# A change to a kernel

A Trainium2 kernel in raw Bass. Each change is traced through the code before it is run; then its result is given, and at the end why.

## The inputs

From the reference program:

~~~python
kernel_name = 'mk_decoder_preln_d4_seqx_r8_a1d446'
~~~

The reference program's inputs, by name, type and shape:

~~~text
x: float32 [8, 256, 128]
ctx_1024: float32 [8, 256, 128]
mask_BxS_ik0: int32 [8, 256]
mask_Bx1xSxS2_ff0: float32 [8, 1, 256, 256]
L0_attn_wq: float32 [128, 128]
L0_attn_wk: float32 [128, 128]
L0_attn_wv: float32 [128, 128]
L0_attn_wo: float32 [128, 128]
L0_attn_norm1_w: float32 [128]
L0_attn_norm2_w: float32 [128]
L0_attn_w1: float32 [512, 128]
L0_attn_w2: float32 [128, 512]
L0_attn_w3: float32 [512, 128]
L0_xattn_Wq: float32 [128, 128]
L0_xattn_bq: float32 [128]
L0_xattn_Wk: float32 [128, 128]
L0_xattn_bk: float32 [128]
L0_xattn_Wv: float32 [128, 128]
L0_xattn_bv: float32 [128]
L0_xattn_Wo: float32 [128, 128]
L0_xattn_bo: float32 [128]
L0_ffn_router_w: float32 [8, 128]
L0_ffn_router_b: float32 [8]
L0_ffn_temperature: float32 [1]
L0_ffn_wg: float32 [8, 128, 256]
L0_ffn_wp: float32 [8, 128, 256]
L0_ffn_wo: float32 [8, 256, 128]
L1_attn_qkv_w: float32 [384, 128]
L1_attn_qkv_b: float32 [384]
L1_attn_proj_w: float32 [128, 128]
L1_attn_proj_b: float32 [128]
L1_xattn_wq: float32 [128, 128]
L1_xattn_wk: float32 [128, 128]
L1_xattn_wv: float32 [128, 128]
L1_xattn_wo: float32 [128, 128]
L1_xattn_bq: float32 [128]
L1_xattn_bk: float32 [128]
L1_xattn_bv: float32 [128]
L1_xattn_bo: float32 [128]
L1_ffn_w_gate: float32 [512, 128]
L1_ffn_w_up: float32 [512, 128]
L1_ffn_w_down: float32 [128, 512]
L2_attn_Wqkv: float32 [384, 128]
L2_attn_bqkv: float32 [384]
L2_attn_gq: float32 [128]
L2_attn_gk: float32 [128]
L2_attn_Wout: float32 [128, 128]
L2_attn_bout: float32 [128]
L2_attn_gout: float32 [128]
L2_xattn_Wq: float32 [128, 1024]
L2_xattn_bq: float32 [1024]
L2_xattn_Wk: float32 [128, 1024]
L2_xattn_bk: float32 [1024]
L2_xattn_Wv: float32 [128, 1024]
L2_xattn_bv: float32 [1024]
L2_xattn_Wo: float32 [1024, 128]
L2_xattn_bo: float32 [128]
L2_ffn_gate_w: float32 [128, 8]
L2_ffn_gate_b: float32 [8]
L2_ffn_w1: float32 [8, 128, 256]
L2_ffn_b1: float32 [8, 256]
L2_ffn_w2: float32 [8, 128, 256]
L2_ffn_b2: float32 [8, 256]
L2_ffn_wg: float32 [8, 256, 256]
L2_ffn_bg: float32 [8, 256]
L2_ffn_w3: float32 [8, 256, 128]
L2_ffn_b3: float32 [8, 128]
L3_attn_qkv_w: float32 [384, 128]
L3_attn_proj_w: float32 [128, 128]
L3_attn_proj_b: float32 [128]
L3_xattn_Wq: float32 [128, 128]
L3_xattn_bq: float32 [128]
L3_xattn_Wk: float32 [128, 128]
L3_xattn_bk: float32 [128]
L3_xattn_Wv: float32 [128, 128]
L3_xattn_bv: float32 [128]
L3_xattn_Wo: float32 [128, 128]
L3_xattn_bo: float32 [128]
L3_ffn_w1: float32 [512, 128]
L3_ffn_b1: float32 [512]
L3_ffn_w2: float32 [128, 512]
L3_ffn_b2: float32 [128]
~~~

## The kernel

This version passes the check below. Parts that the changes do not touch are left out, as marked.

~~~python
import itertools
from contextlib import ExitStack, contextmanager
import numpy as np
import concourse.bass as bass
from concourse import mybir
P = 128
SEQS, SEQ, D = 8, 256, 128
TILES = SEQS * SEQ // P
PT = 4
PAIR = PT * P
PAIRS = TILES // PT
HEADS, HD = 16, 8
GROUPS = 4
Q_PARTS, K_PARTS = (0, 0, 1, 1, 0, 2), (0, 1, 0, 1, 2, 0)
# ... lines 15 to 26 left out
class Link:
    def __init__(self, eng, sem):
        self.eng, self.sem, self.n = eng, sem, 0
    def tick(self, ins):
        self.n += 1
        ins.then_inc(self.sem, 1)
        return self.n
    def upto(self, n):
        self.eng.wait_ge(self.sem, n)
    def settle(self):
        self.eng.wait_ge(self.sem, self.n)
# ... lines 38 to 40 left out
class Core:
    def __init__(self, nc, ctx, layout, ks):
        self.nc, self.layout, self.ks = nc, layout, ks
        sb = lambda name, shape, dt=F32: ctx.enter_context(nc.sbuf_tensor(name, shape, dt))
        self.x = sb("x", [P, TILES * D])
        self.ctxT = sb("ctxT", [P, TILES * P])
# ... lines 47 to 51 left out
        self.mv = sb("mv", [P, TILES, 2])
        self.rstd = sb("rstd", [P, TILES])
# ... lines 54 to 63 stand in the diff
        names = [f"{n}_{b}" for n in ("w_loaded", "x_loaded") for b in range(BUFS)] + ["y_stored_0", "y_stored_1"]
        names += [f"row_{t}" for t in range(TILES)]
        self.routed = {n: ctx.enter_context(nc.semaphore(n)) for n in names}
# ... lines 67 to 70 left out
        self.sems, self.ctx = {}, ctx
        self.ident = self.c("ident")
    def c(self, name):
        o, n = self.layout["const"][name]
        return self.const[:, o:o + n]
    def psb(self, bank):
        return self.ps[:, bank, 0:256].bitcast(BF16)
    def sem(self, name):
        if name not in self.sems:
            self.sems[name] = self.held.enter_context(self.nc.semaphore(name))
        return self.sems[name]
# ... lines 82 to 105 left out
def load_weights(C, eng, k, packed):
    w = C.layout[SUBLAYERS[k]]["_width"]
    h = w // 2
    for a, b in ((0, h), (h, w)):
        eng.dma_start(C.region(k)[:, a:b], packed[SUBLAYERS[k]][:, a:b]).then_inc(C.weights_loaded[k], 16)
def start_sublayer(C, k, ks, packed, setup=None):
# ... lines 112 to 140 left out
    moments(v, L, C, [C.xt(i, t) for t in range(PT)])
# ... lines 142 to 159 left out
def centre_pair(v, C, m, xn, ready):
    for t in range(PT):
        n = m * PT + t
        v.tensor_scalar(xn[:, t, :], C.x[:, n * D:(n + 1) * D], C.mv[:, n, 0:1], C.rstd[:, n:n + 1],
                        ALU.subtract, ALU.mult).then_inc(ready, 1)
# ... lines 165 to 184 left out
class Place:
    def __init__(self, tau, window, jobs):
        self.tau, self.jobs = tau, jobs
        self.n, self.t = divmod(tau, window)
    def job(self, t, ahead):
        m = self.n + ahead
        return m if self.t == t and 0 <= m < self.jobs else None
def attend8(C, k, ks, packed, *, cross, rope=False, causal=False, boundary=None, inner=None):
    nc, w, ps, S = C.nc, C.weights(k), C.ps, C.sem
    kk, V, maxs = C.keys, C.values, C.maxs
    GP, WINDOW = HEADS // 2, HEADS
    SLOTS = PAIRS * WINDOW
# ... lines 197 to 203 stand in the diff
        xn = sb("xn", [P, TILES if rope else PT, D])
        hn = sb("hn", [P, PT, D]) if rope else xn
        hT = sb("hT", [P, PAIR])
# ... lines 207 to 213 stand in the diff
        sums = sb("sums", [P, 2, 2, 4])
        att = sb("att", [P, 2 * PT, D])
# ... lines 216 to 226 left out
            idx = sb("idx", [P, PAIR])
        half = [slice(64 * j, 64 * j + 64) for j in range(2)]
# ... lines 229 to 243 stand in the diff
                at = ks.index(k)
                if at + 1 < len(ks):
                    load_weights(C, sp, ks[at + 1], packed)
                if boundary is not None:
# ... lines 248 to 255 stand in the diff
                def beside_maximum(p):
                    if 0 < p.tau <= SLOTS:
                        g.wait_ge(S("maxs_ready"), p.tau)
                def rotate(m, n):
# ... lines 260 to 286 stand in the diff
                for p in places:
                    for stage, t, ahead, n in stages:
                        m = p.job(t, ahead)
# ... lines 290 to 292 left out
                    if boundary is not None:
                        for b in range(2):
                            for kt in range(2):
                                m = p.job(4 + 2 * b + kt, 1)
                                if m is not None:
                                    if b == kt == 0:
                                        g.wait_ge(S("ranks_ready"), 2 * (m + 1))
                                        if m >= 2:
                                            g.wait_ge(S("p_ready"), WINDOW * (m - 1))
# ... lines 302 to 312 left out
                    else:
                        m = p.job(10, -1)
                        if m is not None:
                            g.wait_ge(S("added"), m + 1)
# ... lines 317 to 320 left out
            def _(v):
# ... lines 322 to 350 left out
                def prepare(m):
# ... lines 352 to 356 left out
                    one = mv[:, m % 2, :, :]
# ... lines 358 to 360 left out
                    first, second, shift = (rstd[:, m % 2, n, :] for n in range(3))
# ... lines 362 to 385 left out
                def add_max(s):
                    m, b, gp = slot(s)
                    v.wait_ge(S("maxT_ready"), s + 1)
                    qh = qs[:, m % 2, gp, b * SEQ:(b + 1) * SEQ]
                    v.tensor_tensor(qh, qh, C.psb(BANK_T)[:, 0:SEQ], ALU.add).then_inc(S("max_in_q"), 1)
                def turned(n, col):
                    return ps[:, BANK_T, SEQ:2 * SEQ].rearrange("p (t j e) -> p t j e", t=2, e=32)[:, :, :, col]
                def invert(g):
                    v.wait_ge(S("pv_turned"), g + 1)
                    return L.tick(v.reciprocal(sums[:, g % 2, :, :], turned(g, HD)))
                def normalise(g, inverted):
                    m, b, h0 = g // (2 * GROUPS), g // GROUPS % 2, (g % GROUPS) * 4 * HD
                    if m >= 2:
                        v.wait_ge(S("attT_ps"), m - 1)
                    t0 = m % 2 * PT + 2 * b
                    dst = att[:, t0:t0 + 2, h0:h0 + 4 * HD].rearrange("p t (j d) -> p t j d", d=HD)
# ... lines 402 to 416 stand in the diff
                        maximum(s)
# ... lines 418 to 430 left out
                    if 0 <= s < SLOTS:
                        v.wait_ge(S("m_used"), s + 1)
# ... lines 433 to 446 stand in the diff
                        if m is not None:
# ... lines 448 to 450 left out
                            bv = w("bv").rearrange("p (h d) -> p h d", d=HD)
                            v.tensor_tensor(V[:, m % 2 * PT:(m % 2 + 1) * PT, :, 0:HD],
                                            ps[:, BANK_B, :].rearrange("p (t h d) -> p t h d", t=PT, d=HD),
                                            bcast(bv, 1, [P, PT, HEADS, HD]), ALU.add).then_inc(S("v_ready"), 1)
                    m = p.job(9, -1)
                    if m is not None:
                        v.wait_ge(S("out_ready"), m + 1)
                        if inner is not None:
                            v.tensor_tensor(inner[:, m * PAIR:(m + 1) * PAIR],
                                            xn[:, m * PT:(m + 1) * PT, :].rearrange("p t d -> p (t d)"),
                                            ps[:, BANK_B, :], ALU.add).then_inc(S("added"), 1)
                        else:
                            v.wait_ge(S("bo_added"), m + 1)
                            v.tensor_tensor(xp(m), xp(m), ps[:, BANK_B, :], ALU.add).then_inc(S("added"), 1)
                    if p.t in ((3,) if rope else (3, 12)):
                        for _ in side:
                            pass
                v.wait_ge(S("added"), PAIRS)
# ... lines 469 to 474 stand in the diff
                    if s >= RING:
                        a.wait_ge(S("pv_ready"), (s - RING) // 2 + 1)
                    if causal:
                        a.activation(probs[:, s % RING, :, 0, :], ps[:, BANK_P:BANK_P + 2, 0:SEQ], ACT.Exp,
                                     scale=HD ** -0.5)
                        a.activation(probs[:, s % RING, :, 1, P:SEQ], ps[:, BANK_P:BANK_P + 2, SEQ + P:2 * SEQ],
                                     ACT.Exp, scale=HD ** -0.5).then_inc(S("probs_ready"), 1)
# ... lines 482 to 485 left out
                def centre(m):
                    a.wait_ge(S("rstd_ready"), m + 1)
                    for t in range(PT):
                        ins = a.activation(xn[:, (m * PT if rope else 0) + t, :],
                                           C.x[:, m * PAIR + t * D:m * PAIR + (t + 1) * D], ACT.Identity,
                                           bias=rstd[:, m % 2, 2, t:t + 1], scale=rstd[:, m % 2, 0, t:t + 1])
# ... lines 492 to 500 left out
                for p in places:
# ... lines 502 to 505 left out
                    if not odd and 0 <= g < SLOTS // 2:
# ... lines 507 to 509 left out
                        a.activation(pv[:, g % 2, :], ps[:, BANK_V, 0:SEQ], ACT.Copy).then_inc(S("pv_copied"), 1)
                    for gp in range(GP):
                        t = Q_LAY + gp + 1
                        m = p.job(t % WINDOW, 1 - t // WINDOW)
                        if m is not None:
# ... lines 515 to 532 stand in the diff
                                a.wait_ge(S("pv_ready"), 2 * GROUPS * (m - 1))
                            a.activation(V[:, m % 2 * PT:(m % 2 + 1) * PT, :, 0:HD],
# ... lines 535 to 541 stand in the diff
                            centre(m)
                        m = p.job(6, 1)
                        if m is not None:
                            a.wait_ge(S("xnT_ps"), m + 1)
                            a.activation(hT[:, :], ps[:, BANK_A, :], ACT.Copy).then_inc(S("hT_ready"), 1)
                        for n, t, ahead, bank, bias in ((0, 8, 1, BANK_A, "bq"), (1, 11, 2, BANK_B, "bk")):
                            m = p.job(t, ahead)
                            if m is not None:
# ... lines 550 to 576 stand in the diff
                        pe.wait_ge(S("m_used"), s)
                    if causal:
                        for qt in range(2):
                            for j in range(2):
                                c = qt * SEQ + qt * P
                                pe.matmul(ps[:, BANK_M + j, c:c + P], maskT[:, 0, :], C.identb[:, :],
# ... lines 583 to 604 left out
                def prob_scores(s):
                    m, b, gp = slot(s)
# ... lines 607 to 647 left out
                def turn_values(s, g):
# ... lines 649 to 652 left out
                    pe.wait_ge(S("pv_copied"), g + 1)
                    for t in range(2):
# ... lines 655 to 668 stand in the diff
                                           w("wv"), start=True, stop=True)
# ... lines 670 to 693 stand in the diff
                            pe.wait_ge(S("hT_ready"), m + 1)
                            yield project(m, BANK_A, "wq", hT[:, :], "q_proj")
                        m = p.job(10, 2)
                        if m is not None:
                            if m:
                                pe.wait_ge(S("v_ready"), m)
                            if m >= 3:
                                pe.wait_ge(S("added"), m - 2)
                            yield project(m, BANK_B, "wk", kvT(m), "k_proj")
                    m = p.job(6, -1)
                    if m is not None:
                        pe.wait_ge(S("normalised"), 2 * GROUPS * (m + 1))
                        if m + 2 < PAIRS:
                            pe.wait_ge(S("v_ready"), m + 3)
                        for t in range(PT):
                            mm = pe.transpose(ps[:, BANK_B, t * P:(t + 1) * P], att[:, m % 2 * PT + t, :], C.ident)
                        yield mm.then_inc(S("attT_ps"), 1)
                    m = p.job(8, -1)
                    if m is not None:
                        pe.wait_ge(S("attT_ready"), m + 1)
                        for t in range(PT):
                            mm = pe.matmul(ps[:, BANK_B, t * P:(t + 1) * P], attT[:, t * P:(t + 1) * P], w("wo"),
                                           start=True, stop=True)
                        yield mm.then_inc(S("out_ready"), 1)
                    for gp in range(GP):
                        t = Q_LAY + gp
                        m = p.job(t % WINDOW, 1 - t // WINDOW)
                        if m is not None:
                            if gp == 0:
                                pe.wait_ge(S("q_parts"), m + 1)
                                pe.wait_ge(S("v_ready"), m + 1)
                                if m >= 2:
                                    pe.wait_ge(S("added"), m - 1)
                                if not rope:
# ... lines 728 to 744 stand in the diff
                        turn_values(s, g)
                    if 0 <= s - 1 < SLOTS:
# ... lines 747 to 751 left out
                    else:
                        next(side, None)
# ... lines 754 to 759 stand in the diff
def swiglu(C, k, y):
    nc, w, ps = C.nc, C.weights(k), C.ps
    FT = 4
    PHASES, LAG = 6, 3
    with ExitStack() as ctx:
        sb = lambda name, shape, dt=F32: ctx.enter_context(nc.sbuf_tensor(f"swiglu_{name}", shape, dt))
        hn = sb("hn", [P, 2, PT, D])
        hT = sb("hT", [P, 2, PAIR])
# ... lines 768 to 770 left out
        sem = lambda m: lambda name: C.sem(f"{name}_{m}")
        with C.turn() as block:
            @block.vector
            def _(v):
# ... lines 775 to 785 left out
                def pair(m):
# ... lines 787 to 789 left out
                    if m >= 2:
                        v.wait_ge(sem(m - 2)("added"), 1)
# ... lines 792 to 808 left out
                    v.tensor_tensor(xs, xs, ps[:, B + 1, :], ALU.add).then_inc(S("added"), 1)
                weave([pair(m) for m in range(PAIRS)], PHASES, LAG)
                v.wait_ge(sem(PAIRS - 1)("added"), 1)
# ... lines 812 to 817 left out
                        a.wait_ge(sem(m - 2)("added"), 1)
# ... lines 819 to 833 left out
            def _(pe):
                def pair(m):
# ... lines 836 to 839 left out
                        pe.wait_ge(sem(m - 2)("added"), 1)
# ... lines 841 to 846 left out
                    for h in range(2):
                        for f in (2 * h, 2 * h + 1):
                            if f >= 2:
                                pe.wait_ge(S("gated_ready"), f - 1)
                            bank = B + 2 * (f % 2)
# ... lines 852 to 865 left out
def choose_two(v, L, C, g, sel, top, n, tmp):
    m, c, cm = tmp
    first = bcast(C.c("first"), 1, [P, n, 8])
# ... lines 869 to 881 left out
class Sorting:
    def __init__(self, C, name, nth, experts, sb):
        self.C, self.nth, self.experts = C, nth, experts
# ... lines 885 to 889 left out
        self.before = sb("before", [P, P])
# ... lines 891 to 899 left out
        self.slot = sb("slot", [P, G])
# ... lines 901 to 906 left out
        self.table = sb("table", [P, HALVES * SLICES], I32)
        self.wt = sb("wt", [P, BUFS, self.lay["_width"]])
# ... lines 909 to 911 left out
    def part(self, j, name):
# ... lines 913 to 920 left out
    def constants(self, g):
        C, E, ready = self.C, 8, self.C.sem("constants")
        first = C.c("first")
# ... lines 924 to 931 left out
        S, n, ps = self.C.sem, TILES * 8, self.C.ps
# ... lines 933 to 941 left out
        C, S, E, G = self.C, self.C.sem, 8, 2 * TILES
        n, W, ps = TILES * E, HALVES * SLICES, self.C.ps
# ... lines 944 to 986 left out
        C, S = self.C, self.C.sem
# ... lines 988 to 991 left out
        S, G, W, ps = self.C.sem, 2 * TILES, HALVES * SLICES, self.C.ps
# ... lines 993 to 1001 left out
        C, S = self.C, self.C.sem
# ... lines 1003 to 1027 left out
        C, S = self.C, self.C.sem
# ... lines 1029 to 1033 left out
        C, S = self.C, self.C.sem
# ... lines 1035 to 1041 left out
        C, S = self.C, self.C.sem
# ... lines 1043 to 1065 left out
    S = C.sem
    for n in range(TILES):
        pe.wait_ge(S("xn_odd" if n % 2 else "xn_even"), n // 2 + 1)
        mm = pe.transpose(C.ps[:, n // PT, (n % PT) * P:(n % PT + 1) * P], xn[:, n, :], C.ident)
# ... lines 1070 to 1084 left out
        self.C, self.nth = C, nth
    def fetch(self, g, m):
        C = self.C
# ... lines 1088 to 1096 left out
        C = self.C
# ... lines 1098 to 1103 left out
        C = self.C
# ... lines 1105 to 1114 left out
def sinkhorn_moe(C, k, ks, packed):
    nc, w, ps = C.nc, C.weights(k), C.ps
    E, FT, ROUNDS, N = 8, 2, 3, SLICE
    LOGITS, RANKS, TABLE = 7, 6, 5
    with ExitStack() as ctx:
        sb = lambda name, shape, dt=F32: ctx.enter_context(nc.sbuf_tensor(f"moe0_{name}", shape, dt))
        R = Sorting(C, "experts0", C.routings(), packed["experts0"], sb)
        xn = sb("xn", [P, TILES, D])
        shift = sb("shift", [P, TILES])
        hT = sb("hT", [P, 2, PAIR])
# ... lines 1125 to 1296 left out
        C.tail = Return(C, R.nth)
def top2_moe(C, k, ks, packed):
    nc, w, ps = C.nc, C.weights(k), C.ps
    E, FT, N = 8, 2, SLICE
    LOGITS, RANKS, TABLE = 7, 6, 5
    with ExitStack() as ctx:
        sb = lambda name, shape, dt=F32: ctx.enter_context(nc.sbuf_tensor(f"moe2_{name}", shape, dt))
        R = Sorting(C, "experts2", C.routings(), packed["experts2"], sb)
        xn = sb("xn", [P, TILES, D])
        shift = sb("shift", [P, TILES])
        hT = sb("hT", [P, 2, PAIR])
# ... lines 1308 to 1433 left out
        C.tail = Return(C, R.nth)
# ... lines 1435 to 1441 left out
    nc, w, ps = C.nc, C.weights(k), C.ps
# ... lines 1443 to 1445 left out
        sb = lambda name, shape, dt=F32: ctx.enter_context(nc.sbuf_tensor(f"flow_{name}", shape, dt))
        xn = sb("xn", [P, 2, PT, D])
        hT = sb("hT", [P, 2, PAIR])
# ... lines 1449 to 1473 left out
        ones = C.c("ones")
        sem = lambda m: lambda name: C.sem(f"{name}_{m}")
# ... lines 1476 to 1513 left out
                        v.wait_ge(sem(m - 2)("added"), 1)
# ... lines 1515 to 1562 left out
                    v.tensor_tensor(xs, xs, ps[:, B + 2, :], ALU.add).then_inc(S("added"), 1)
                weave([pair(m) for m in range(PAIRS)], PHASES, LAG)
                v.wait_ge(sem(PAIRS - 1)("added"), 1)
# ... lines 1566 to 1575 left out
                        a.wait_ge(sem(m - 2)("added"), 1)
# ... lines 1577 to 1617 left out
                        pe.wait_ge(sem(m - 2)("added"), 1)
# ... lines 1619 to 1675 left out
        mm = pe.transpose(C.ps[:, turn_bank, t * P:(t + 1) * P], att[:, t, :], C.ident)
# ... lines 1677 to 1679 left out
        mm = pe.matmul(C.ps[:, out_bank, t * P:(t + 1) * P], attT[:, t * P:(t + 1) * P], w("proj"),
                       start=True, stop=True)
# ... lines 1682 to 1689 left out
    nc, w, ps = C.nc, C.weights(k), C.ps
# ... lines 1691 to 1694 left out
        sb = lambda name, shape, dt=F32: ctx.enter_context(nc.sbuf_tensor(f"lin_{name}", shape, dt))
        xn = sb("xn", [P, 2, PT, D])
        hT = sb("hT", [P, 2, PAIR])
# ... lines 1698 to 1727 left out
        heads, ones = C.c("heads"), C.c("ones")
        sem = lambda m: lambda name: C.sem(f"{name}_{m}")
# ... lines 1730 to 1741 left out
                        v.wait_ge(sem(m - 2)("added"), 1)
# ... lines 1743 to 1811 left out
                    v.tensor_tensor(xs, xs, o[:, r, :, :].rearrange("p t d -> p (t d)"), ALU.add).then_inc(S("added"), 1)
                weave([pair(m) for m in range(PAIRS)], PHASES, LAG)
                v.wait_ge(sem(PAIRS - 1)("added"), 1)
# ... lines 1815 to 1830 left out
                        g.wait_ge(sem(m - 2)("added"), 1)
# ... lines 1832 to 1843 left out
                        a.wait_ge(sem(m - 2)("added"), 1)
# ... lines 1845 to 1886 left out
                        pe.wait_ge(sem(m - 2)("added"), 1)
# ... lines 1888 to 1940 left out
    nc, w, ps = C.nc, C.weights(k), C.ps
# ... lines 1942 to 1945 left out
        sb = lambda name, shape, dt=F32: ctx.enter_context(nc.sbuf_tensor(f"blocks_{name}", shape, dt))
        xn = sb("xn", [P, 2, PT, D])
        hT = sb("hT", [P, 2, PAIR])
# ... lines 1949 to 1964 left out
        sem = lambda m: lambda name: C.sem(f"{name}_{m}")
# ... lines 1966 to 1998 left out
                        v.wait_ge(sem(m - 2)("added"), 1)
# ... lines 2000 to 2037 left out
                    v.tensor_tensor(xs, xs, ps[:, B0, :], ALU.add).then_inc(S("added"), 1)
                weave([pair(m) for m in range(PAIRS)], PHASES, LAG)
                v.wait_ge(sem(PAIRS - 1)("added"), 1)
# ... lines 2041 to 2046 left out
                        a.wait_ge(sem(m - 2)("added"), 1)
# ... lines 2048 to 2071 left out
                        pe.wait_ge(sem(m - 2)("added"), 1)
# ... lines 2073 to 2123 left out
def bit_ffn(C, k, ks, packed):
    nc, w, ps = C.nc, C.weights(k), C.ps
    F, FT = 4 * D, 4
    PHASES, LAG = 7, 4
    with ExitStack() as ctx:
        sb = lambda name, shape, dt=F32: ctx.enter_context(nc.sbuf_tensor(f"bit_{name}", shape, dt))
# ... lines 2130 to 2133 left out
        wt = sb("wt", [P, 3, F])
# ... lines 2135 to 2151 left out
        sem = lambda m: lambda name: C.sem(f"{name}_{m}")
        bf16 = lambda bank: ps[:, bank, :].bitcast(BF16)
        with C.turn() as block:
# ... lines 2155 to 2175 left out
                        v.wait_ge(sem(m - 2)("added"), 1)
# ... lines 2177 to 2226 left out
                v.wait_ge(sem(PAIRS - 1)("added"), 1)
# ... lines 2228 to 2250 left out
                        a.wait_ge(sem(m - 2)("added"), 1)
# ... lines 2252 to 2278 left out
            def _(pe):
                def pair(m):
# ... lines 2281 to 2285 left out
                        pe.wait_ge(sem(m - 2)("added"), 1)
# ... lines 2287 to 2294 left out
                    for half in range(2):
                        for t in range(2 * half, 2 * half + 2):
                            bank = B + 2 * (t % 2)
# ... lines 2298 to 2319 left out
                pe.matmul(ps[:, 7, 0:4], C.c("ones"), wscale[:, :], start=True, stop=True).then_inc(C.sem("sums"), 1)
                weave([pair(m) for m in range(PAIRS)], PHASES, LAG)
def int8_ffn(C, k, ks, packed, out):
    nc, w, ps = C.nc, C.weights(k), C.ps
    F, FT, EPS = 4 * D, 4, 1e-8
    HALF = TILES // 2
    with ExitStack() as ctx:
        sb = lambda name, shape, dt=F32: ctx.enter_context(nc.sbuf_tensor(f"int8_{name}", shape, dt))
# ... lines 2328 to 2407 left out
                    v.tensor_tensor(xs, xs, ps[:, 4 + m, :], ALU.add).then_inc(S("added"), 1)
# ... lines 2409 to 2513 left out
def wide_attention(C, k, ks, packed, maskd):
    nc, w, S, ps = C.nc, C.weights(k), C.sem, C.ps
    DK, M = 64, 8
    SLOTS = SEQS * M
    BANK_S, BANK_T, BANK_V, BANK_A, BANK_B = 0, 2, 4, 6, 7
    QK = 6
    half = [slice(DK * j, DK * j + DK) for j in range(2)]
    with ExitStack() as ctx:
        sb = lambda name, shape, dt=F32: ctx.enter_context(nc.sbuf_tensor(f"wide_{name}", shape, dt))
        xn = sb("xn", [P, 2, D])
        hT = sb("hT", [P, SEQ])
# ... lines 2525 to 2528 left out
        kk = sb("k", [P, 4, SEQ])
        bq = sb("bq", [P, M])
        V = sb("v", [P, 2, 2, M * P])
# ... lines 2532 to 2547 left out
        with C.turn() as block:
# ... lines 2549 to 2567 left out
            def _(v):
# ... lines 2569 to 2583 left out
                def prepare(m):
# ... lines 2585 to 2587 left out
                    one = mv[:, m % 2, :, :]
# ... lines 2589 to 2591 left out
                    first, shift = rstd[:, m % 2, 0, :], rstd[:, m % 2, 1, :]
# ... lines 2593 to 2603 left out
                for p in places:
# ... lines 2605 to 2625 left out
                    if 0 <= s - 1 < SLOTS:
# ... lines 2627 to 2631 left out
                        for j in range(2):
                            for qt in range(2):
                                one = pr[:, r % 3, j, qt, :]
# ... lines 2635 to 2647 left out
                    if m is not None:
                        v.wait_ge(S("out_ready"), m + 1)
                        v.wait_ge(S("bo_added"), m + 1)
                        v.tensor_tensor(xp(m), xp(m), ps[:, BANK_B, 0:SEQ], ALU.add).then_inc(S("added"), 1)
# ... lines 2652 to 2654 left out
                v.wait_ge(S("added"), SEQS)
            @block.scalar
            def _(a):
                a.wait_ge(C.weights_loaded[k], 32)
                a.wait_ge(S("bias_scaled"), 1)
                for p in places:
# ... lines 2661 to 2669 left out
                    if m is not None:
                        a.wait_ge(S("hT_ps"), m + 1)
                        a.activation(hT[:, :], ps[:, BANK_B, 0:SEQ], ACT.Copy).then_inc(S("hT_ready"), 1)
                    m, u = projected(p.tau - 1)
                    if m is not None:
                        a.wait_ge(S("qk_proj"), M * m + u + 1)
                        a.activation(q[:, u % 4, :], ps[:, BANK_A, 0:SEQ], ACT.Identity, bias=bq[:, u:u + 1],
                                     scale=DK ** -0.5)
                        a.activation(kk[:, u % 4, :], ps[:, BANK_A, SEQ:2 * SEQ], ACT.Identity,
                                     bias=w("bk")[:, u:u + 1]).then_inc(S("qk_copied"), 1)
# ... lines 2680 to 2683 left out
                    if 0 <= s < SLOTS:
                        a.wait_ge(S("masked"), s + 1)
                        for j in range(2):
                            for qt in range(2):
                                n = 2 * j + qt
                                ins = a.activation(pr[:, s % 3, j, qt, :], sc[:, s % 2, j, qt, :], ACT.Exp,
                                                   bias=nm[:, s % 2, n:n + 1], accum_out=sums[:, s % 2, n:n + 1])
                        ins.then_inc(S("exp_done"), 1)
                    m = p.job(6, 2)
                    if m is not None:
# ... lines 2694 to 2696 left out
                        for t in range(2):
                            a.activation(xn[:, t, :], C.x[:, m * SEQ + t * D:m * SEQ + (t + 1) * D], ACT.Identity,
                                         bias=rstd[:, m % 2, 1, t:t + 1], scale=rstd[:, m % 2, 0, t:t + 1])\
# ... lines 2700 to 2705 stand in the diff
                    pe.wait_ge(S("qk_copied"), s + 1)
                    if s:
                        pe.wait_ge(S("scores_used"), 4 * s)
                    for qt in range(2):
                        for j in range(2):
                            mm = pe.matmul(ps[:, BANK_S + j, qt * SEQ:(qt + 1) * SEQ],
                                           q[half[j], u % 4, qt * P:(qt + 1) * P], kk[half[j], u % 4, :],
# ... lines 2713 to 2739 left out
                def beside(p):
                    m, u = projected(p.tau)
                    if m is not None:
# ... lines 2743 to 2747 left out
                        yield pe.matmul(ps[:, BANK_A, SEQ:2 * SEQ], w("wk")[:, u * P:(u + 1) * P], cT(m),
                                        start=True, stop=True).then_inc(S("qk_proj"), 1)
                    for n in range(4):
                        m = p.job(n + 1, 1)
                        if m is not None:
                            if n:
                                pe.wait_ge(S("v_ready"), 4 * m + n)
                            elif m >= 3:
                                pe.wait_ge(S("added"), m - 2)
# ... lines 2757 to 2793 left out
                        pass
def decoder(nc, xd, ctxTd, boundary, maskd, packed, layout, out, normed, expert_out, ks):
# ... lines 2796 to 2801 stand in the diff
                    yield C.lay[:, 0, part, :].rearrange("p (h r) -> p h r", r=64)[:, :, HD * slot:HD * (slot + 1)]
        with C.turn() as block:
            @block.sync
            def _(sp):
                sp.dma_start(C.const[:, :], packed["const"]).then_inc(C.const_loaded, 16)
# ... lines 2807 to 2832 stand in the diff
                a.wait_ge(C.const_loaded, 16)
                a.wait_ge(C.sem("lay_cleared"), 1)
                for dst in lay_rows(1):
                    L.tick(a.activation(dst, C.ident.rearrange("p (h d) -> p h d", d=HD), ACT.Copy))
# ... lines 2837 to 2866 left out
        attend8(C, k, ks, packed, cross=False, rope=True, causal=True, inner=inner)
# ... lines 2868 to 2879 left out
def constants():
# ... lines 2881 to 2894 left out
    aug = np.zeros((2, 64), f)
# ... lines 2896 to 2909 left out
def pack(a):
# ... lines 2911 to 2915 left out
    def by_expert(m):
        e, kk, n = m.shape
# ... lines 2918 to 2922 left out
    parts = {
# ... lines 2924 to 2957 left out
    for name, part in parts.items():
# ... lines 2959 to 2989 left out
~~~

## The check

Each version is built for the chip and then run in the instruction-level simulator with its race detector on. The run must end, and the outputs must be finite and agree with the reference within bounds. A version can fail by a data race, a semaphore race, a deadlock, NaN or inf, wrong values, a read of memory that it has not written, or a refusal by the build. The simulator fills memory that was never written with NaN and refuses most reads of bytes that still belong to an earlier tile. The race detector takes semaphore waits and drains, with what follows from them, as order. Queue order serves between TensorE's matmuls and transposes, except in the row-tile case below; on another engine it does not order a compute instruction's write after an earlier compute instruction's read, whatever the distance. It also counts as data races, when nothing orders them, two engines on one PSUM bank and 32-partition quadrant, reads included; two matmuls from different row tiles of one tiling mode into one bank and quadrant; and two Pool instructions in which different Q7 cores both read or both write the same 16 partitions, the cores being counted from each operand's start partition. A wait on an engine's compute instruction covers its earlier compute instructions. Most reads of SBUF or PSUM bytes last written under another tensor's name are refused, padding included.

## Change 1, to the kernel above

~~~diff
--- before.py
+++ after.py
@@ -54,10 +54,12 @@
         self.nwt = [sb("newton_a", [P, 64]), sb("newton_v", [P, 64])]
         self.ps = ctx.enter_context(nc.psum_tensor("ps", [P, 8, 512], F32))
         self.lay = sb("lay", [P, 1, 3, HEADS * 64], BF16)
+        self.klay = sb("klay", [P, 3, HEADS // 2, P], BF16)
         self.keys = sb("keys", [P, 2, HEADS // 2, PAIR], BF16)
         self.values = sb("values", [P, 2 * PT, HEADS, 32])
         self.maxs = sb("maxs", [P, 2, 2, P], BF16)
         self.loaded = ctx.enter_context(nc.semaphore("loaded"))
+        self.context_loaded = ctx.enter_context(nc.semaphore("context_loaded"))
         self.const_loaded = ctx.enter_context(nc.semaphore("const_loaded"))
         self.stored = ctx.enter_context(nc.semaphore("stored"))
         self.weights_loaded = [ctx.enter_context(nc.semaphore(f"weights_loaded_{n}")) for n in SUBLAYERS]
@@ -197,7 +199,9 @@
     RING = 4
     BANK_M, BANK_P, BANK_T, BANK_V, BANK_A, BANK_B = 0, 2, 4, 5, 6, 7
     masked = boundary is not None or causal
-    Q_LAY = 12
+    Q_LAY = 13 if rope else 12
+    KEY_BANKS = (BANK_P, BANK_P + 1, BANK_T, BANK_V)
+    KEYS_AT = -5 if rope else -8
     lay_bank = lambda gp: (BANK_B, BANK_A)[gp % 2]
     with ExitStack() as ctx:
         sb = lambda name, shape, dt=F32: ctx.enter_context(nc.sbuf_tensor(f"{SUBLAYERS[k]}_{name}", shape, dt))
@@ -207,7 +211,9 @@
         rotc = sb("rotc", [P, 2, 2, PAIR]) if rope else None
         full = rotc[:, :, 0, :] if rope else sb("full", [P, 2, PAIR])
         rest = rotc[:, :, 1, :] if rope else sb("rest", [P, 2, PAIR])
-        parts = sb("parts", [P, 2, 3, PAIR], BF16)
+        q_parts = sb("q_parts", [P, 3, PAIR], BF16)
+        k_parts = sb("k_parts", [P, 2, 3, PAIR], BF16)
+        table = sb("table", [P, 1])
         qs = sb("qs", [P, 2, GP, PAIR], BF16)
         probs = sb("probs", [P, RING, 2, 2, SEQ])
         pv = sb("pv", [P, 2, SEQ])
@@ -229,15 +235,26 @@
         kvT = lambda m, a=0, b=PAIR: C.ctxT[:, m * PAIR + a:m * PAIR + b] if cross else hT[:, a:b]
         xp = lambda m: C.x[:, m * PAIR:(m + 1) * PAIR]
         slot = lambda s: (s // WINDOW, s % WINDOW // GP, s % GP)
+        parts = lambda m, n, part: k_parts[:, m % 2, part, :] if n else q_parts[:, part, :]
+        def parts_free(eng, m, n):
+            if n == 0:
+                if m:
+                    eng.wait_ge(S("q_laid"), GP * m)
+            elif m == 2:
+                eng.wait_ge(S("keys_placed"), GP)
+            elif m > 2:
+                eng.wait_ge(S("k_laid"), 192 * (m - 2))
         places = [Place(tau, WINDOW, PAIRS) for tau in range(-3 * WINDOW, SLOTS + 12)]
-        def lay_keys(eng, m, halves):
+        def rope_bank(m, n):
+            return BANK_A if m else (BANK_A, BANK_B, BANK_M, BANK_M + 1)[n]
+        def lay_keys(eng, m):
             eng.wait_ge(S("k_parts"), m + 1)
             if m >= 2:
                 eng.wait_ge(S("p_ready"), WINDOW * (m - 1))
             for part_slot, part in enumerate(K_PARTS):
-                for j in halves:
+                for j in range(2):
                     r0 = 64 * j + HD * part_slot
-                    eng.dma_start(kk[r0:r0 + HD, m % 2, :, :], parts[half[j], 1, part, :]).then_inc(S("k_laid"), 16)
+                    eng.dma_start(kk[r0:r0 + HD, m % 2, :, :], parts(m, 1, part)[half[j]]).then_inc(S("k_laid"), 16)
         with C.turn() as block:
             @block.sync
             def _(sp):
@@ -248,8 +265,8 @@
                     for m in range(PAIRS):
                         sp.dma_start(bnd[:, m, :], boundary[0:1, m * PAIR:(m + 1) * PAIR].to_broadcast([P, PAIR]))\
                           .then_inc(S("boundary_loaded"), 16)
-                for m in range(PAIRS):
-                    lay_keys(sp, m, range(1 if m == 0 else 2))
+                for m in range(1, PAIRS):
+                    lay_keys(sp, m)
             @block.gpsimd
             def _(g):
                 L = Link(g, S("pool_step"))
@@ -260,27 +277,26 @@
                     g.wait_ge(S("rotated"), 4 * m + (4, 2)[n])
                     L(g.tensor_tensor(full[:, n, :], rotc[:, n, 0, :], rotc[:, n, 1, :], ALU.add))
                 def first(m, n):
-                    if m:
-                        g.wait_ge(S("q_laid"), GP * m) if n == 0 else g.wait_ge(S("k_laid"), 192 * m)
-                    L(g.tensor_copy(parts[:, n, 0, :], full[:, n, :]))
+                    parts_free(g, m, n)
+                    L(g.tensor_copy(parts(m, n, 0), full[:, n, :]))
                 def remainder(m, n):
                     if not rope:
                         g.wait_ge(S(("q_full", "k_full")[n]), m + 1)
-                    L(g.tensor_tensor(rest[:, n, :], full[:, n, :], parts[:, n, 0, :], ALU.subtract))
+                    L(g.tensor_tensor(rest[:, n, :], full[:, n, :], parts(m, n, 0), ALU.subtract))
                 def second(m, n):
-                    if m and not rope:
-                        g.wait_ge(S("q_laid"), GP * m) if n == 0 else g.wait_ge(S("k_laid"), 192 * m)
-                    L(g.tensor_copy(parts[:, n, 1, :], rest[:, n, :]))
+                    if not rope:
+                        parts_free(g, m, n)
+                    L(g.tensor_copy(parts(m, n, 1), rest[:, n, :]))
                 def third(m, n):
-                    g.tensor_tensor(parts[:, n, 2, :], rest[:, n, :], parts[:, n, 1, :], ALU.subtract)\
+                    g.tensor_tensor(parts(m, n, 2), rest[:, n, :], parts(m, n, 1), ALU.subtract)\
                      .then_inc(S(("q_parts", "k_parts")[n]), 1)
                 if causal:
                     g.tensor_copy(maskT[:, 0, :], C.c("causalT")).then_inc(S("mask_ready"), 1)
                 g.wait_ge(C.weights_loaded[k], 32)
                 if rope:
-                    stages = [(rotate, 9, 2, 1), (first, 10, 2, 1), (remainder, 11, 2, 1), (second, 12, 2, 1),
-                              (third, 13, 2, 1), (rotate, 14, 2, 0), (first, 15, 2, 0), (remainder, 0, 1, 0),
-                              (second, 1, 1, 0), (third, 2, 1, 0)]
+                    stages = [(rotate, 8, 1, 1), (first, 8, 1, 1), (remainder, 9, 1, 1), (second, 9, 1, 1),
+                              (third, 10, 1, 1), (rotate, 11, 1, 0), (first, 11, 1, 0), (remainder, 12, 1, 0),
+                              (second, 12, 1, 0), (third, 13, 1, 0)]
                 else:
                     stages = [(remainder, 9, 1, 0), (second, 10, 1, 0), (third, 11, 1, 0),
                               (remainder, 12, 2, 1), (second, 13, 2, 1), (third, 14, 2, 1)]
@@ -402,15 +418,22 @@
                     L.upto(inverted)
                     v.tensor_tensor(dst, turned(g, slice(0, HD)), bcast(sums[:, g % 2, :, :], 3, [P, 2, 4, HD]),
                                     ALU.mult).then_inc(S("normalised"), 1)
+                def copy_key(gp):
+                    v.wait_ge(S("keys_placed"), gp + 1)
+                    v.tensor_scalar(kk[:, 0, gp, :], ps[:, KEY_BANKS[gp % 4], :], C.c("aug")[:, 0:1], None, ALU.add)\
+                     .then_inc(S("keys_copied"), 1)
                 v.wait_ge(C.weights_loaded[k], 32)
                 side = iter(())
                 for p in places:
                     s = p.tau
+                    if p.tau == KEYS_AT + 1:
+                        for gp in range(GP):
+                            copy_key(gp)
                     if boundary is not None:
                         m = p.job(0, 1)
                         if m is not None:
                             side = ranks(m)
-                    m = p.job(10, 3) if rope else p.job(4, 2)
+                    m = p.job(10, 2) if rope else p.job(4, 2)
                     if m is not None:
                         side = prepare(m)
                     if 0 <= s < SLOTS:
@@ -433,14 +456,15 @@
                         v.tensor_tensor(rows_of(s)[:, :, :, AUG], whole(s), rows_of(s)[:, :, :, AUG + 1],
                                         ALU.subtract).then_inc(S("maxs_ready"), 1)
                     if rope:
-                        for n, a, t, table in ((1, 0, 7, "cosK"), (1, 1, 8, "sinK"),
-                                               (0, 0, 9, "cosF"), (0, 1, 10, "sinF")):
-                            m = p.job(t, 2)
+                        for n, a, t, angles in ((1, 0, 7, "cosK"), (1, 1, 8, "sinK"),
+                                                (0, 0, 9, "cosF"), (0, 1, 10, "sinF")):
+                            m = p.job(t, 1)
                             if m is not None:
                                 v.wait_ge(S("qk_proj"), 4 * m + 2 * (1 - n) + a + 1)
                                 if m:
                                     v.wait_ge(S(("q_parts", "k_parts")[n]), m)
-                                v.tensor_tensor(rotc[:, n, a, :], ps[:, BANK_A, :], C.c(table), ALU.mult)\
+                                v.tensor_tensor(rotc[:, n, a, :], ps[:, rope_bank(m, 2 * (1 - n) + a), :], C.c(angles),
+                                                ALU.mult)\
                                  .then_inc(S("rotated"), 1)
                     else:
                         m = p.job(5, 1)
@@ -469,6 +493,7 @@
             @block.scalar
             def _(a):
                 L = Link(a, S("scalar_step"))
+                a.activation(table[:, :], C.c("ones")[:, 0:1], ACT.Exp)
                 a.wait_ge(C.weights_loaded[k], 32)
                 def exps(s):
                     a.wait_ge(S("p_ready"), s + 1)
@@ -515,18 +540,18 @@
                             a.wait_ge(S("q_laid"), GP * m + gp + 1)
                             a.activation(qs[:, m % 2, gp, :], ps[:, lay_bank(gp), :], ACT.Copy).then_inc(S("q_ready"), 1)
                     if rope:
-                        m = p.job(4, 2)
+                        m = p.job(4, 1)
                         if m is not None:
                             a.wait_ge(S("rms_ready"), m + 1)
                             if m:
                                 a.wait_ge(S("xnT_ps"), m)
                             centre(m)
                             rescale(m)
-                        m = p.job(6, 2)
+                        m = p.job(6, 1)
                         if m is not None:
                             a.wait_ge(S("xnT_ps"), m + 1)
                             a.activation(hT[:, :], ps[:, BANK_A, :], ACT.Copy, scale=w("norm1")).then_inc(S("hT_ready"), 1)
-                        m = p.job(5, 1)
+                        m = p.job(11, 1)
                         if m is not None:
                             a.wait_ge(S("v_proj"), m + 1)
                             if m >= 2:
@@ -535,7 +560,7 @@
                                          ps[:, BANK_B, :].rearrange("p (t h d) -> p t h d", t=PT, d=HD), ACT.Copy)\
                              .then_inc(S("v_ready"), 1)
                     else:
-                        m = p.job(13, 2)
+                        m = p.job(2, 1)
                         if m is not None:
                             if m:
                                 a.wait_ge(S("xnT_ps"), m)
@@ -550,27 +575,30 @@
                                 a.wait_ge(S(("q_proj", "k_proj")[n]), m + 1)
                                 if m:
                                     a.wait_ge(S(("q_parts", "k_parts")[n]), m)
-                                    a.wait_ge(S("q_laid"), GP * m) if n == 0 else a.wait_ge(S("k_laid"), 192 * m)
+                                parts_free(a, m, n)
                                 a.activation(full[:, n, :], ps[:, bank, :], ACT.Identity, bias=w(bias))
-                                a.activation(parts[:, n, 0, :], ps[:, bank, :], ACT.Identity, bias=w(bias))\
+                                a.activation(parts(m, n, 0), ps[:, bank, :], ACT.Identity, bias=w(bias))\
                                  .then_inc(S(("q_full", "k_full")[n]), 1)
                     m = p.job(7, -1)
                     if m is not None:
                         a.wait_ge(S("attT_ps"), m + 1)
                         a.activation(attT[:, :], ps[:, BANK_B, :], ACT.Copy).then_inc(S("attT_ready"), 1)
-                    if p.tau == -WINDOW:
-                        lay_keys(a, 0, (1,))
             @block.tensor
             def _(pe):
                 pe.wait_ge(C.weights_loaded[k], 32)
+                if cross:
+                    pe.wait_ge(C.context_loaded, 16)
                 if causal:
                     pe.wait_ge(S("mask_ready"), 1)
                 def max_scores(s):
                     m, b, gp = slot(s)
                     if s % WINDOW < GP:
                         pe.wait_ge(S("q_ready"), GP * m + gp + 1)
+                    if s < GP:
+                        pe.wait_ge(S("keys_copied"), gp + 1)
                     if s % WINDOW == 0:
-                        pe.wait_ge(S("k_laid"), 192 * (m + 1))
+                        if m:
+                            pe.wait_ge(S("k_laid"), 192 * m)
                         if boundary is not None:
                             pe.wait_ge(S("mask_ready"), 4 * (m + 1))
                     if s:
@@ -655,14 +683,28 @@
                         mm = pe.transpose(ps[:, BANK_T, SEQ + t * P:SEQ + (t + 1) * P], pv[:, g % 2, t * P:(t + 1) * P],
                                           C.ident)
                     mm.then_inc(S("pv_turned"), 1)
+                def place_key(gp):
+                    bank = KEY_BANKS[gp % 4]
+                    if gp == 0:
+                        pe.wait_ge(S("k_parts"), 1)
+                    if gp >= 4:
+                        pe.wait_ge(S("keys_copied"), gp - 3)
+                    for part in range(3):
+                        mm = pe.matmul(ps[:, bank, :], C.klay[:, part, gp, :], parts(0, 1, part), start=part == 0,
+                                       stop=part == 2)
+                    mm.then_inc(S("keys_placed"), 1)
                 def project(m, bank, wt, src, done):
                     pe.matmul(ps[:, bank, :], w(wt), src, start=True, stop=True).then_inc(S(done), 1)
                 def beside(p):
-                    m = p.job(4, 1)
+                    m = p.job(10 if rope else 4, 1)
                     if m is not None:
                         if m:
                             pe.wait_ge(S("q_ready"), GP * m - 1)
-                        elif not rope:
+                            if rope and m >= 2:
+                                pe.wait_ge(S("added"), m - 1)
+                        elif rope:
+                            pe.wait_ge(S("rotated"), 2)
+                        else:
                             pe.wait_ge(S("k_full"), 1)
                         for t in range(PT):
                             mm = pe.matmul(ps[:, BANK_B, t * P:(t + 1) * P], kvT(m, t * P, (t + 1) * P),
@@ -670,24 +712,25 @@
                             if t == 1:
                                 yield
                         yield mm.then_inc(S("v_proj"), 1)
-                    m = p.job(5, 2 if rope else 1)
+                    m = p.job(5, 1)
                     if m is not None:
                         if m:
-                            pe.wait_ge(S("q_ready"), GP * (m - 1) if rope else GP * m)
+                            pe.wait_ge(S("q_ready"), GP * m)
                         for t in range(PT):
                             pe.wait_ge(S("xn_ready"), PT * m + t + 1)
                             mm = pe.transpose(ps[:, BANK_A, t * P:(t + 1) * P], hn[:, t, :], C.ident)
                         yield mm.then_inc(S("xnT_ps"), 1)
                     if rope:
-                        m = p.job(6, 2)
+                        m = p.job(6, 1)
                         if m is not None:
                             pe.wait_ge(S("hT_ready"), m + 1)
-                            yield project(m, BANK_A, "wk", hT[:, :], "qk_proj")
+                            yield project(m, rope_bank(m, 0), "wk", hT[:, :], "qk_proj")
                         for n, t, wt in ((1, 7, "wk_swapped"), (2, 8, "wq"), (3, 9, "wq_swapped")):
-                            m = p.job(t, 2)
+                            m = p.job(t, 1)
                             if m is not None:
-                                pe.wait_ge(S("rotated"), 4 * m + n)
-                                yield project(m, BANK_A, wt, hT[:, :], "qk_proj")
+                                if m:
+                                    pe.wait_ge(S("rotated"), 4 * m + n)
+                                yield project(m, rope_bank(m, n), wt, hT[:, :], "qk_proj")
                     else:
                         m = p.job(7, 1)
                         if m is not None:
@@ -728,17 +771,20 @@
                                     pe.wait_ge(S("k_full"), min(m + 2, PAIRS))
                             elif gp == 1:
                                 if rope:
-                                    pe.wait_ge(S("rotated"), 4 * min(m + 2, PAIRS))
+                                    pe.wait_ge(S("rotated"), 4 * (m + 1))
                             else:
                                 pe.wait_ge(S("q_ready"), GP * m + gp - 1)
                             for part in range(3):
                                 mm = pe.matmul(ps[:, lay_bank(gp), :], C.lay[:, 0, part, gp * P:(gp + 1) * P],
-                                               parts[:, 0, part, :], start=part == 0, stop=part == 2)
+                                               parts(m, 0, part), start=part == 0, stop=part == 2)
                                 if part < 2:
                                     yield
                             yield mm.then_inc(S("q_laid"), 1)
                 for p in places:
                     s = p.tau
+                    if p.tau == KEYS_AT:
+                        for gp in range(GP):
+                            place_key(gp)
                     side = beside(p)
                     g, odd = divmod(s - 6, 2)
                     if not odd and 0 <= g < SLOTS // 2:
@@ -754,6 +800,8 @@
                     if 0 <= s + 1 < SLOTS:
                         max_scores(s + 1)
                     if 0 <= s - 1 < SLOTS:
+                        if s == 1:
+                            pe.wait_ge(S("keys_copied"), GP)
                         prob_scores(s - 1)
                     for _ in side:
                         pass
@@ -2700,6 +2748,7 @@
                              .then_inc(S("xn_ready"), 1)
             @block.tensor
             def _(pe):
+                pe.wait_ge(C.context_loaded, 16)
                 pe.wait_ge(C.weights_loaded[k], 32)
                 def scores(s):
                     u = s % M
@@ -2796,6 +2845,10 @@
     with ExitStack() as ctx:
         C = Core(nc, ctx, layout, ks)
         C.normed, C.expert_out = normed, expert_out
+        def klay_rows(slot):
+            dst = C.klay[:, K_PARTS[slot], :, :].rearrange("p g (j r) -> p g j r", r=64)
+            return (dst[:, :, :, HD * slot:HD * (slot + 1)],
+                    C.ident.rearrange("p (j d g) -> p g j d", j=2, d=HD))
         def lay_rows(half):
             for slot, part in enumerate(Q_PARTS):
                 if slot % 2 == half:
@@ -2807,26 +2860,31 @@
                 sp.dma_start(C.x[:, :].rearrange("p (t d) -> p t d", d=D),
                              xd.rearrange("(t p) d -> p t d", p=P)).then_inc(C.loaded, 16)
                 load_weights(C, sp, ks[0], packed)
-                sp.dma_start(C.ctxT[:, :], ctxTd).then_inc(C.loaded, 16)
+                sp.dma_start(C.ctxT[:, :], ctxTd).then_inc(C.context_loaded, 16)
             @block.gpsimd
             def _(g):
                 L = Link(g, C.sem("pool_step"))
+                g.memset(C.klay[:, :, :, :], 0.0).then_inc(C.sem("klay_cleared"), 1)
                 L.tick(g.memset(C.maxs[:], 0.0))
                 L.tick(g.memset(C.values[:, :, :, HD:HD + 1], 1.0))
                 L(g.memset(C.values[:, :, :, HD + 1:32], 0.0))
-                L(g.memset(C.keys[96:128, :, :, :], 1.0))
+                L(g.memset(C.keys[96:128, 1, :, :], 1.0))
             @block.vector
             def _(v):
                 L = Link(v, C.sem("vector_step"))
                 v.memset(C.lay[:, :, :, :], 0.0).then_inc(C.sem("lay_cleared"), 1)
-                L.tick(v.memset(C.keys[32:64, :, :, :], 1.0))
+                L.tick(v.memset(C.keys[32:64, 1, :, :], 1.0))
                 v.wait_ge(C.const_loaded, 16)
                 v.wait_ge(C.sem("lay_cleared"), 1)
                 L.tick(v.tensor_copy(C.identb[:, :], C.ident))
                 for dst in lay_rows(0):
                     L.tick(v.tensor_copy(dst, C.ident.rearrange("p (h d) -> p h d", d=HD)))
+                v.wait_ge(C.sem("klay_cleared"), 1)
+                for slot in range(len(K_PARTS)):
+                    dst, one = klay_rows(slot)
+                    L.tick(v.tensor_copy(dst, one))
                 L.settle()
-                v.wait_ge(C.loaded, 32)
+                v.wait_ge(C.loaded, 16)
             @block.scalar
             def _(a):
                 L = Link(a, C.sem("scalar_step"))
~~~

### Trace

1. The hunks in order.
   - Core: adds `klay` [P,3,8,128] bf16 (6144 B per partition) and the semaphore `context_loaded`.
   - attend8 setup: `Q_LAY` is 13 for rope. `KEY_BANKS` is (2,3,4,5). `KEYS_AT` is -5 for rope, -8 otherwise.
   - Buffers: `parts` splits into `q_parts` (single) and `k_parts` (two deep). `table` [P,1] is new.
   - Helpers: `parts_free`, `rope_bank`. `lay_keys` loses its halves.
   - Sync: `lay_keys` runs for pairs 1 to 3 only, and scalar's share goes.
   - Pool: new part buffers. Rope stages move to t=8..13, ahead 1.
   - Vector: `copy_key` after `KEYS_AT`. Rope `prepare` moves to (10,2). The rotations move to ahead 1 and read `rope_bank`.
   - Scalar: an Exp into `table`. Rope centre moves to (4,1), hT to (6,1), V copy to (11,1). The other centre moves to (2,1).
   - PE: `context_loaded` and `keys_copied` waits, and `place_key`. Rope V projection moves from (4,1) to (10,1), the transposes to (5,1), the projections to ahead 1. The `rotated` wait changes.
   - wide_attention: a `context_loaded` wait.
   - decoder: `klay` is filled, only keys buffer 1 is set to ones, and `C.loaded` is awaited to 16.

2. Constants: `TILES` = 8·256/128 = 16, `PAIRS` = 4, `WINDOW` = 16, `SLOTS` = 64. Places run from tau -48 to 75. `job(t, ahead)` gives `n + ahead`, so pair m with ahead a falls at tau = 16(m-a)+t.

3. Does `klay` reproduce the DMA layout? The DMA sends source partition 64j+8d+g to row 64j+8·slot+d of group g. `"p (j d g) -> p g j d"` sets column 64j+8·slot+d of group g from ident column 64j+8d+g. These agree. Each output row takes at most one part through a one, so the sum is exact. Pool clears `klay` with `klay_cleared`, and vector waits on it before copying. Its writer precedes every read.

4. Are rows 48..63 and 112..127 of keys buffer 0 written? `copy_key` writes all 128 partitions as PSUM plus `C.c("aug")[:, 0:1]`, which is a legal vector operation with one PSUM input. The values of `aug` are in lines left out.

5. Key banks. `place_key(4)` waits `keys_copied` 1, and so on up to group 7, which waits 4. `copy_key(gp)` waits `keys_placed` gp+1. Banks 2 and 3 are next used by `prob_scores(0)`, guarded by `pe.wait_ge(S("keys_copied"), GP)`. Bank 4 is reused for turned maxima, which follow vector's first maximum and so follow all eight copies in vector's own stream. No conflict is found.

6. Rope start, pair 0. wk goes to bank 6, wk_swapped to 7, wq to 0, wq_swapped to 1, at tau -10..-7. Vector reads them at -9..-6. `third(0,1)` falls at -6 and `third(0,0)` at -3. V projection at tau -6 writes bank 7 after `rotated` 2, which is the read of bank 7. `max_scores(0)` reuses banks 0 and 1 at tau -1, behind a lay that waits `q_parts` 1, itself behind `rotated` 4. Ordered.

7. k buffers. Pair 1 takes the fresh buffer 1. Pair 2 waits `keys_placed` 8, pair 3 waits `k_laid` 192. Could pair 2's DMAs help meet 192? They start after `p_ready` 16. `prob_scores(15)` is issued at tau 16, after `max_scores(16)` at tau 15 waited `k_laid` 192. The counts cannot mix.

8. The context load. PE waits `context_loaded` 16 before its ctxT reads in cross and wide attention. Vector's wait on `C.loaded` of 16 matches the single DMA left there. Any reader in left-out lines cannot be judged.

9. The moved V projection: which waits depend on its place? It writes bank 7 at `job(10, 1)`: pair 0 at tau -6, pair 1 at 10, pair 2 at 26, pair 3 at 42. Scalar's copy at `job(11, 1)` raises `v_ready` to 1, 2, 3, 4 at tau -5, 11, 27, 43. Vector's `v_ready` increment is in the non-rope branch only.

10. Own waits of the projection: pair 1 waits `q_ready` 7. Pair 2 waits `q_ready` 15 and `added` 1. `added` 1 comes from vector's `job(9, -1)` at tau 25, after PE's output projection at tau 24 and the attT transposes at tau 22.

11. The attT transposes are unchanged:
   `m = p.job(6, -1)`, then `pe.wait_ge(S("normalised"), 2 * GROUPS * (m + 1))`, then `if m + 2 < PAIRS: pe.wait_ge(S("v_ready"), m + 3)`.
   Pair 0 falls at tau 22. 0+2 < 4 holds, so PE waits `v_ready` ≥ 3.

12. Can the third increment come before tau 22 on PE? It needs `v_proj` ≥ 3, the matmuls of pair 2. With the old `job(4, 1)` they were issued at tau 20, ahead of the wait. Now they are issued at tau 26, in the same PE stream and behind the wait. `for _ in side: pass` drains each place before the next, so tau 26 cannot be reached early. `v_ready` stays at 2.

13. Is there another way out? Scalar at tau 27 waits `v_proj` 3, which PE has not issued. Moreover pair 2's projection waits `added` 1, which depends on these very transposes. PE waits for ever, and the other engines stop behind it.

14. Is this code reached? `attend8(C, k, ks, packed, cross=False, rope=True, causal=True, inner=inner)` takes it, and the wait carries no rope condition. The non-rope call keeps V projection at (4,1), with pair 2 at tau 20 before tau 22, so it closes there.

15. Remaining places. Non-rope centre at (2,1) puts pair 0 at tau -14, before its transposes at -11 and after `prepare` at -28. `table` is written from loaded constants and never read. Added SBUF is about 9.2 KiB (6144 + 3072 + `table`), and the total cannot be formed from the printed lines.

16. Weighing: steps 3 to 8 show no fault in the printed lines. Steps 11 to 13 give a certain cycle on every schedule: PE at tau 22 waits for `v_ready` 3, whose only producer depends on PE's own later instructions at tau 26. The forecast is a hang in the rope attention.

Verdict before the run: it deadlocks (chance of passing: 3 in 100).

### Result

The version deadlocked.

~~~text
DeadlockException: Deadlock detected!
simulate(): machine quiescent with 19 timeline(s) still parked — deadlock:
  Core 0: PE waits for ACT, ACT waits for PE.
  Core 0: PE is stuck at I-2583 (Matmult, kernel.py:752): v_ready (Sem176) is 2 and must be >= 3. ACT I-1418 (Activation, kernel.py:559) would add 1, but comes 20 instructions after I-1390, where ACT is stuck; 1 more instruction would add to it.
  Core 0: ACT is stuck at I-1390 (EventSemaphore, just before kernel.py:535): pv_ready (Sem179) is 9 and must be >= 10. PE I-2599 (Matmult, kernel.py:669) would add 1, but comes 14 instruc
~~~

## Trying a fix

Steps 11 to 13 already found this fault. PE, with `v_ready` at 2 of 3, is in pair 0's attT transposes. ACT I-1418 is pair 2's V copy; its projection sits behind PE's wait. ACT needs `pv_ready` 10, also from later PE work. Rope must wait only for pair m+1's copy.

~~~diff
--- before.py
+++ after.py
@@ -747,6 +747,7 @@
                     if m is not None:
                         pe.wait_ge(S("normalised"), 2 * GROUPS * (m + 1))
-                        if m + 2 < PAIRS:
-                            pe.wait_ge(S("v_ready"), m + 3)
+                        v_ahead = 1 if rope else 2
+                        if m + v_ahead < PAIRS:
+                            pe.wait_ge(S("v_ready"), m + v_ahead + 1)
                         for t in range(PT):
                             mm = pe.transpose(ps[:, BANK_B, t * P:(t + 1) * P], att[:, m % 2 * PT + t, :], C.ident)
~~~

Rope transposes at tau 22, 38 and 54 now wait for `v_ready` 2, 3 and 4, raised at 11, 27 and 43, so the cycle is gone. Bank 7's lay for `gp` 2 is also cleared: `max_scores` of pair m+1 has already waited for its `q_ready`. The last pair follows `added` through `normalised`. Non-rope counts stay. The risk is a second fault in the unprinted lines or in later pairs and sublayers, which this hang kept from running. Chance of passing: 77 in 100.

The patched version passed the check.

The pass confirms that the cycle is gone; the patched version was not run on a chip. It cures the fault and gives up no part of the change. "Rope must wait only for pair m+1's copy" is too strong: the first Q layout of pair m+1 has already waited for that count, so the new wait is redundant. The try names only the lay for `gp` 2. The last lay in bank 7 before pair 0's transposes is `gp` 6 of pair 1, and it is cleared in the same way, by `max_scores(22)` at tau 21.

## Why change 1 failed

The rule comes from the code: an in-order stream cannot wait for an increment that depends on its own later instruction. Before the change the projection at tau 20 preceded the wait at tau 22, as it still does without rope. A chip would hang too (not run); the Trainium skill's page "Debugging Trainium Hangs" lists unsatisfiable waits as a cause.

The trace in hindsight. The forecast was right. Steps 9 to 13 decided it. Step 13 is false in "Scalar at tau 27 waits `v_proj` 3": ACT never gets there, being stuck earlier at `pv_ready`. The cycle stands either way. Step 15 is false in "about 9.2 KiB": 6144 + 3072 + 4 = 9220 B, which is 9.0 KiB. Step 4 left the values of `aug` open, step 8 the unseen ctxT readers and step 15 the SBUF total. The patched version keeps all three unchanged and passed, so none fails this check.

To carry over. When work is moved to a later place in a software pipeline, list every wait on its completion semaphore and on the semaphores that other engines raise from it, as `v_ready` is raised from `v_proj`. Include the waits in the issuing engine's own stream, and recompute for each pair whether the producer can still be reached without passing the wait.
